# A change to a kernel

A Trainium2 kernel in Tile for eight cores. Each change is traced through the code before it is run; then its result is given, and at the end why.

## The inputs

From the reference program:

~~~python
kernel_name = 'mk_adj_resnorm_d2_adj_512_ea45e1'
~~~

The reference program's inputs, by name, type and shape, before any split over the cores:

~~~text
x: bfloat16 [3327, 512]
adj: bfloat16 [3327, 3327]
L0_gnn_W: bfloat16 [4, 512, 128]
L0_gnn_b: bfloat16 [4, 128]
L0_gnn_a_self: bfloat16 [4, 128]
L0_gnn_a_neigh: bfloat16 [4, 128]
L1_gnn_W_sa: bfloat16 [512, 512]
L1_gnn_a_sa: bfloat16 [1, 1024]
L1_gnn_W_gcnb: bfloat16 [512, 512]
L1_gnn_b_gcnb: bfloat16 [512]
L1_gnn_Wa: bfloat16 [1, 1024]
L1_gnn_ba: bfloat16 [1]
L1_gnn_Wb: bfloat16 [1, 1024]
L1_gnn_bb: bfloat16 [1]
~~~

## The kernel

This version passes the check below.

~~~python
from concourse import mybir
import concourse.bass as bass
from concourse.expressions import smin
from concourse.masks import make_identity
BF = mybir.dt.bfloat16
F32 = mybir.dt.float32
ALU = mybir.AluOpType
AF = mybir.ActivationFunctionType
ET = mybir.EngineType
GROUPS = [list(range(8))]
D = 512
H = 4
NR = 416
NJ = [128, 128, 128, 32]
OFF = [0, 128, 288, 256]
POOL_SLOTS = {0, 2, 4, 6, 9, 12, 14, 17, 19, 22}
def ti(s):
    return 3 * (s % 8) + s // 8 if s < 24 else s
def input_shard_spec():
    return {}
def kernel(tc, ins, outs):
    nc = tc.nc
    with tc.manual_schedule(engines={ET.PE, ET.Activation, ET.DVE, ET.Pool, ET.SP}):
        body(tc, nc, ins, outs[0])
def body(tc, nc, ins, out):
    x, adj = ins["x"], ins["adj"]
    pid = nc.partition_id()
    q0 = pid * 128
    ra = pid * 16 + 3072
    rb = smin(pid * 16 + 3200, 3311)
    ctx = []
    def open_pool(**k):
        p = tc.tile_pool(**k)
        ctx.append(p)
        return p.__enter__()
    cst = open_pool(name="cst", bufs=1)
    pp = open_pool(name="psum", bufs=8, space=bass.MemoryType.PSUM)
    work = open_pool(name="work", bufs=2)
    ppool = open_pool(name="ppool", bufs=10)
    def bank(dt=F32):
        return pp.tile([128, 512 if dt == F32 else 1024], dt, name="bank", tag="bank")
    warm = cst.tile([128, D], BF, name="warm")
    nc.vector.memset(warm[:], 0.0)
    A3 = cst.tile([128, 3328], BF, name="A3")
    nc.vector.memset(A3[:], 0.0)
    W0 = cst.tile([128, H, 4, 128], BF, name="W0")
    nc.scalar.dma_start(out=W0[:], in_=ins["L0_gnn_W"][:, :, :].rearrange("h (p c) o -> p h c o", c=4))
    sm = cst.tile([8, 128], BF, name="sm")
    brow = cst.tile([1, 2, D], BF, name="brow")
    Xo = cst.tile([128, 4, D], BF, name="Xo")
    nc.gpsimd.memset(Xo[:, 3, :], 0.0)
    xm = x[0:3072, :].rearrange("(j q) f -> q j f", j=3)
    am = adj[0:3072, :].rearrange("(j q) f -> q j f", j=3)
    nc.sync.dma_start(out=sm[0:4, :], in_=ins["L0_gnn_a_self"][:, :])
    nc.scalar.dma_start(out=sm[4:8, :], in_=ins["L0_gnn_a_neigh"][:, :])
    nc.sync.dma_start(out=Xo[:, 0:3, :], in_=xm[bass.ds(q0, 128), :, :])
    nc.sync.dma_start(out=Xo[0:16, 3, :], in_=x[bass.ds(ra, 16), :])
    nc.sync.dma_start(out=Xo[16:32, 3, :], in_=x[bass.ds(rb, 16), :])
    Ac = [cst.tile([128, 3, 1024 if cc < 3 else 256], BF, name=f"Ac{cc}", tag=f"big{cc}") for cc in range(4)]
    def load_a(eng, cc):
        lo, w = 1024 * cc, (1024 if cc < 3 else 255)
        eng.dma_start(out=Ac[cc][:, :, 0:w], in_=am[bass.ds(q0, 128), :, lo:lo + w])
    load_a(nc.sync, 0)
    nc.sync.dma_start(out=A3[0:16, 0:3327], in_=adj[bass.ds(ra, 16), :])
    nc.sync.dma_start(out=A3[16:32, 0:3327], in_=adj[bass.ds(rb, 16), :])
    nc.scalar.dma_start(out=brow[:, 0, :], in_=ins["L0_gnn_b"][:, :].rearrange("(a h) o -> a (h o)", a=1))
    ident = cst.tile([128, 128], BF, name="ident")
    make_identity(nc, ident[:])
    ones = cst.tile([128, 128], BF, name="ones")
    nc.vector.memset(ones[:], 1.0)
    def filler(k, n=512):
        bw = bank()
        for _ in range(k):
            nc.tensor.matmul(bw[:, 0:n], lhsT=warm[:, 0:128], rhs=warm[:, 0:n], start=True, stop=True)
    filler(12)
    mhalf = cst.tile([128, 1], F32, name="mhalf")
    nc.vector.memset(mhalf[:], -0.5)
    town = cst.tile([128, 4, H], F32, name="town")
    nc.vector.memset(town[:], 0.0)
    sown = cst.tile([128, 4, H], F32, name="sown")
    nc.vector.memset(sown[:], 0.0)
    A25 = cst.tile([128, 4, 128], BF, name="A25")
    nc.gpsimd.memset(A25[:], 0.0)
    def arow(s, j):
        if s == 25:
            return A25[:, j, :]
        if j == 3:
            return A3[:, 128 * s:128 * s + 128]
        return Ac[s // 8][:, j, 128 * (s % 8):128 * (s % 8) + 128]
    aT = cst.tile([128, 8], BF, name="aT")
    b = bank(BF)
    nc.tensor.transpose(b[:, 0:8], sm[:], ident[:8, :8])
    nc.vector.tensor_copy(aT[:], b[:, 0:8])
    def wT_mm(src):
        bs = []
        for h2 in range(2):
            b = bank(BF)
            for hi in range(2):
                for c in range(4):
                    nc.tensor.transpose(b[:, 512 * hi + 128 * c:512 * hi + 128 * c + 128], src(c, 2 * h2 + hi), ident[:])
            bs.append(b)
        return bs
    def wT_ev(bs, dst, engs):
        for h2, b in enumerate(bs):
            dv = dst[:, 2 * h2:2 * h2 + 2, :].rearrange("p a b -> p (a b)")
            if engs[h2] == 0:
                nc.vector.tensor_copy(dv, b[:])
            else:
                nc.scalar.copy(dv, b[:])
    W0T = cst.tile([128, 4, D], BF, name="W0T", tag="WT")
    wT_ev(wT_mm(lambda c, h: W0[:, h, c, :]), W0T, (0, 1))
    XT = cst.tile([128, 4, NR], BF, name="XT", tag="XT")
    for c2 in range(2):
        b = bank(BF)
        bv = b[:].rearrange("p (c n) -> p c n", c=2)
        for ci in range(2):
            for j in range(4):
                nc.tensor.transpose(bv[:, ci, OFF[j]:OFF[j] + NJ[j]], Xo[:, j, (2 * c2 + ci):D:4], ident[:, :NJ[j]])
        nc.vector.tensor_copy(XT[:, 2 * c2:2 * c2 + 2, :], bv[:, :, 0:NR])
    filler(2, 384)
    b = bank()
    Wa = cst.tile([128, 4, 8], BF, name="Wa")
    bv = b[:, 0:32].rearrange("p (c k) -> p c k", c=4)
    for h in range(H):
        for c in range(4):
            nc.tensor.matmul(bv[:, c, h:8:4], lhsT=W0T[:, h, 128 * c:128 * c + 128], rhs=aT[:, h:8:4], start=True, stop=True)
    nc.vector.tensor_copy(Wa[:], bv)
    tall = cst.tile([128, 26, H], F32, name="tall")
    FA = [cst.tile([128, 8 if j < 3 else 2, 516], BF, name=f"FA{j}", tag=f"fa{j}") for j in range(4)]
    AT = cst.tile([128, 26, NR], BF, name="AT")
    abank = {}
    def build_mm(s0):
        b = bank(BF)
        bv = b[:].rearrange("p (c n) -> p c n", c=2)
        for si in range(2):
            for j in range(4):
                nc.tensor.transpose(bv[:, si, OFF[j]:OFF[j] + NJ[j]], arow(s0 + si, j), ident[:, :NJ[j]])
        abank[s0] = bv
    def build_ev(s0, eng):
        if eng == 0:
            nc.vector.tensor_copy(AT[:, s0:s0 + 2, :], abank[s0][:, :, 0:NR])
        else:
            nc.scalar.copy(AT[:, s0:s0 + 2, :], abank[s0][:, :, 0:NR])
    filler(2, 384)
    with tc.collective(replica_groups=GROUPS, shared_outs=[tall[:]] + [f[:] for f in FA], sems=5) as cc:
        sem = cc.sems
        b = bank()
        for j in range(4):
            for c in range(4):
                nc.tensor.matmul(b[:NJ[j], 8 * j:8 * j + 8], lhsT=XT[:, c, OFF[j]:OFF[j] + NJ[j]], rhs=Wa[:, c, :],
                                 start=c == 0, stop=c == 3)
        nc.vector.tensor_copy(town[:, 0:3, :], b[:, 0:24].rearrange("p (j h) -> p j h", h=8)[:, :, 4:8])
        nc.vector.tensor_copy(town[0:32, 3, :], b[0:32, 28:32])
        nc.vector.memset(Ac[1][0:1, 0, 0:2], 0.0)
        inc = cc.remote_dma_broadcast_einops(
            tall[:, 0:24, :].rearrange("p (r j) h -> p r (j h)", j=3), town[:, 0:3, :].rearrange("p j h -> p (j h)"),
            remote_sem=sem[0], repeat="R p f -> S p R f")
        inc += cc.remote_dma_broadcast_einops(tall[:, 24, :], town[0:16, 3, :], remote_sem=sem[0], repeat="R p f -> S (R p) f")
        inc += cc.remote_dma_broadcast_einops(tall[:, 25, :], town[16:32, 3, :], remote_sem=sem[0], repeat="R p f -> S (R p) f")
        nc.vector.tensor_copy(sown[:, 0:3, :], b[:, 0:24].rearrange("p (j h) -> p j h", h=8)[:, :, 0:4])
        nc.vector.tensor_copy(sown[0:32, 3, :], b[0:32, 24:28])
        wown = cst.tile([128, 4, H], F32, name="wown")
        nc.scalar.activation(wown[:], town[:], AF.Exp)
        u = cst.tile([128, H, NR], BF, name="u", tag="u")
        sB = []
        def own_s(h):
            b = bank()
            for c in range(4):
                nc.tensor.matmul(b[:, 0:NR], lhsT=Wa[:, c, h:h + 1].to_broadcast([128, 128]), rhs=XT[:, c, :], start=c == 0, stop=c == 3)
            if h < 3:
                nc.scalar.activation(u[:, h, :], b[:, 0:NR], AF.Exp, scale=0.8)
            else:
                sB.append(b)
        finc = {}
        fbank = {}
        def feats_mm(j):
            n = NJ[j]
            b = bank()
            for c in range(4):
                nc.tensor.matmul(b[:n, :], lhsT=XT[:, c, OFF[j]:OFF[j] + n], rhs=W0[:, :, c, :], start=c == 0, stop=False)
            nc.tensor.matmul(b[:n, :], lhsT=ones[0:1, 0:n], rhs=brow[:, 0, :], start=False, stop=True)
            fbank[j] = b
        def feats(j):
            n = NJ[j]
            b = fbank[j]
            f = cst.tile([128, H, 129], BF, name=f"fo{j}", tag=f"fo{j}")
            nc.vector.tensor_tensor(f[:n, :, 0:128], b[:n, :].rearrange("p (h o) -> p h o", h=H),
                                    wown[:n, j, :].unsqueeze(2).to_broadcast([n, H, 128]), ALU.mult)
            nc.vector.tensor_copy(f[:n, :, 128:129], wown[:n, j, :].unsqueeze(2))
            fs = f[:].rearrange("p h o -> p (h o)")
            if j < 3:
                finc[j] = cc.remote_dma_broadcast_einops(FA[j][:], fs, remote_sem=sem[1 + j], repeat="R p f -> S p R f")
            else:
                i0 = cc.remote_dma_broadcast_einops(FA[3][:, 0, :], fs[0:16], remote_sem=sem[4], repeat="R p f -> S (R p) f")
                i0 += cc.remote_dma_broadcast_einops(FA[3][:, 1, :], fs[16:32], remote_sem=sem[4], repeat="R p f -> S (R p) f")
                finc[3] = i0
        own_s(0)
        own_s(3)
        own_s(1)
        cc.wait_inc(sem[0], inc, acquire=[tall[:]])
        nt8 = cst.tile([128, 26, H], F32, name="nt8")
        nc.vector.tensor_scalar(nt8[:], tall[:], -0.8, None, ALU.mult)
        v = cst.tile([128, 26, H], F32, name="v")
        nc.scalar.activation(v[:], nt8[:], AF.Exp)
        own_s(2)
        build_mm(0)
        load_a(nc.sync, 1)
        build_mm(2)
        feats_mm(0)
        build_mm(4)
        feats_mm(1)
        build_mm(6)
        feats_mm(2)
        feats_mm(3)
        acc = [bank() for _ in range(4)]
        accR = bank()
        def aslice(jn, h):
            q = 4 * jn + h
            return acc[q // 3], 129 * (q % 3)
        pend = []
        done = [0, 0]
        def flush():
            for (P, f) in pend:
                for h in range(H):
                    nc.tensor.matmul(accR[32 * h:32 * h + 32, 0:129], lhsT=P[:, h, OFF[3]:OFF[3] + 32], rhs=f[:, 129 * h:129 * h + 129],
                                     start=done[1] == 0, stop=done[1] == 25, tile_position=(0, 32 * h), skip_group_check=True)
                done[1] += 1
            pend.clear()
        def mm(s, P):
            f = FA[s // 8][:, s % 8, :]
            for jn in range(3):
                for h in range(H):
                    a, o = aslice(jn, h)
                    nc.tensor.matmul(a[:, o:o + 129], lhsT=P[:, h, OFF[jn]:OFF[jn] + 128], rhs=f[:, 129 * h:129 * h + 129],
                                     start=(done[0] == 0 and o == 0), stop=done[0] == 25, skip_group_check=True)
            done[0] += 1
            pend.append((P, f))
            if done[0] in (5, 10, 15, 20, 23, 26):
                flush()
        Ps, Pts, rrs = {}, {}, {}
        due = []
        WsT = cst.tile([128, 4, D], BF, name="WsT", tag="WT")
        Wsa = cst.tile([128, 4, D], BF, name="Wsa")
        aT1 = cst.tile([128, 24], BF, name="aT1")
        V = cst.tile([128, 4, 2], BF, name="V")
        def act_r(i):
            rrs[i] = work.tile([128, NR], F32, name="rr", bufs=3)
            nc.scalar.activation(rrs[i][:], sB[0][:, 0:NR], AF.Relu, bias=tall[:, ti(i), 3:4])
        def mask(i):
            P = ppool.tile([128, H, NR], BF, name="P", tag="P")
            eng = nc.gpsimd if i in POOL_SLOTS else nc.vector
            eng.tensor_tensor(P[:], Pts.pop(i)[:], AT[:, i, :].unsqueeze(1).to_broadcast([128, H, NR]), ALU.mult)
            Ps[i] = P
            due.append((i + (4 if i in POOL_SLOTS and i < 20 else 3 if i in POOL_SLOTS else 1), i))
            due.sort()
        def step(i):
            if i % 2 == 0 and i + 8 < 26:
                build_mm(i + 8)
            Pts[i] = work.tile([128, H, NR], BF, name="Pt", tag="Pt", bufs=4)
            if i + 1 < 26:
                act_r(i + 1)
            nc.scalar.activation(Pts[i][:, 3, :], rrs.pop(i)[:], AF.Exp, scale=0.8, bias=nt8[:, ti(i), 3:4])
            if i % 2 == 1 and i >= 3 and i + 5 < 26:
                build_ev(i + 5, 0 if i in (7, 13) else 1)
            for h in range(3):
                nc.vector.tensor_scalar(Pts[i][:, h, :], u[:, h, :], v[:, ti(i), h:h + 1], None, ALU.max)
            if i > 0:
                mask(i - 1)
            if i in (1, 2, 3):
                feats(i)
            for _ in range(2):
                if i >= 5 and due and due[0][0] <= i - 1:
                    s_ = due.pop(0)[1]
                    mm(s_, Ps.pop(s_))
            if i == 20:
                wsb.append(wT_mm(lambda c, o: Wsa[:, c, 128 * o:128 * o + 128]))
            if i == 24:
                b = bank(BF)
                nc.tensor.transpose(b[:, 0:24], sm1[:], ident[:24, :24])
                nc.scalar.copy(aT1[:], b[:, 0:24])
        wsb = []
        act_r(0)
        step(0)
        build_ev(0, 0)
        feats(0)
        nc.vector.memset(Ac[2][0:1, 0, 0:2], 0.0)
        load_a(nc.sync, 2)
        load_a(nc.sync, 3)
        build_ev(2, 1)
        step(1)
        build_ev(4, 1)
        step(2)
        build_ev(6, 1)
        step(3)
        for j in range(4):
            cc.wait_inc(sem[1 + j], finc[j], acquire=[FA[j][:]])
    nc.vector.memset(Wsa[0:1, 0, 0:2], 0.0)
    nc.sync.dma_start(out=Wsa[:], in_=ins["L1_gnn_W_sa"][:, :].rearrange("(c p) f -> p c f", p=128))
    Wg = cst.tile([128, 4, D], BF, name="Wg")
    nc.sync.dma_start(out=Wg[:], in_=ins["L1_gnn_W_gcnb"][:, :].rearrange("(c p) f -> p c f", p=128))
    sm1 = cst.tile([24, 128], BF, name="sm1")
    nc.sync.dma_start(out=sm1[0:8, :], in_=ins["L1_gnn_a_sa"][:, :].rearrange("a (c p) -> (a c) p", p=128))
    nc.sync.dma_start(out=sm1[8:16, :], in_=ins["L1_gnn_Wa"][:, :].rearrange("a (c p) -> (a c) p", p=128))
    nc.sync.dma_start(out=sm1[16:24, :], in_=ins["L1_gnn_Wb"][:, :].rearrange("a (c p) -> (a c) p", p=128))
    nc.sync.dma_start(out=brow[:, 1, :], in_=ins["L1_gnn_b_gcnb"][:].rearrange("(a f) -> a f", a=1))
    bab = cst.tile([1, 2], BF, name="bab")
    nc.sync.dma_start(out=bab[:, 0:1], in_=ins["L1_gnn_ba"][:].rearrange("(a f) -> a f", a=1))
    nc.sync.dma_start(out=bab[:, 1:2], in_=ins["L1_gnn_bb"][:].rearrange("(a f) -> a f", a=1))
    for i in range(4, 26):
        step(i)
        if i == 11:
            nc.gpsimd.tensor_copy(A25[:, 0:3, 0:112], Ac[3][:, :, 128:240])
            nc.gpsimd.tensor_copy(A25[:, 0:3, 113:128], Ac[3][:, :, 240:255])
            nc.gpsimd.tensor_copy(A25[0:32, 3, 0:112], A3[0:32, 3200:3312])
            nc.gpsimd.tensor_copy(A25[0:32, 3, 113:128], A3[0:32, 3312:3327])
    mask(25)
    wT_ev(wsb[0], WsT, (1, 1))
    for _, s in due:
        mm(s, Ps.pop(s))
    b = bank()
    bv = b[:, 0:8].rearrange("p (c k) -> p c k", c=4)
    for c in range(4):
        for oc in range(4):
            nc.tensor.matmul(bv[:, c, :], lhsT=WsT[:, oc, 128 * c:128 * c + 128], rhs=aT1[:, oc:8:4], start=oc == 0, stop=oc == 3)
    vbank = bv
    def ln_a(y, p, eps):
        st = work.tile([128, 6], F32, name="st")
        nc.vector.bn_stats(st[p, :], y)
        return st, y, p, eps
    def ln_b(q):
        st, y, p, eps = q
        mv = work.tile([128, 2], F32, name="mv", bufs=3)
        nc.vector.bn_aggr(mv[p, :], st[p, :])
        rstd = work.tile([128, 1], F32, name="rstd", bufs=3)
        ve = work.tile([128, 1], F32, name="ve")
        nc.vector.tensor_scalar(ve[p, :], mv[p, 1:2], eps, None, ALU.add)
        nc.gpsimd.tensor_tensor(rstd[p, :], ve[p, :], mhalf[p, :], ALU.pow)
        return y, p, mv, rstd
    def ln_c(q, dst):
        y, p, mv, rstd = q
        nc.vector.tensor_scalar(dst, y, mv[p, 0:1], rstd[p, :], ALU.subtract, ALU.mult)
    at = cst.tile([128, 4, D], BF, name="at")
    rzs = {}
    def norm_rz(j):
        rz = rzs[j] = work.tile([128, H], F32, name="rz", bufs=4)
        if j < 3:
            h = 0
            while h < H:
                a, o = aslice(j, h)
                k = min(H - h, 3 - o // 129)
                nc.vector.reciprocal(rz[:, h:h + k], a[:, o + 128:o + 129 * k:129])
                h += k
        else:
            nc.vector.reciprocal(rz[:, 0:1], accR[:, 128:129])
    def norm_at(j):
        rz = rzs[j]
        if j < 3:
            for h in range(H):
                a, o = aslice(j, h)
                if j == 0 and h == 3:
                    nc.vector.tensor_scalar(at[:, j, 128 * h:128 * h + 128], a[:, o:o + 128], rz[:, h:h + 1], 0.0, ALU.mult, ALU.max)
                else:
                    nc.scalar.activation(at[:, j, 128 * h:128 * h + 128], a[:, o:o + 128], AF.Relu, scale=rz[:, h:h + 1])
        else:
            for h in range(H):
                nc.scalar.activation(at[0:32, 3, 128 * h:128 * h + 128], accR[32 * h:32 * h + 32, 0:128], AF.Relu,
                                     scale=rz[32 * h:32 * h + 32, 0:1])
    x1 = cst.tile([128, 4, D], BF, name="x1")
    nc.gpsimd.memset(x1[:, 3, :], 0.0)
    x1T = cst.tile([128, 4, NR], BF, name="x1T", tag="XT")
    XA = [cst.tile([128, 8 if j < 3 else 2, D], BF, name=f"XA{j}", tag=f"big{j}") for j in range(4)]
    sro = cst.tile([128, 4], F32, name="sro")
    nc.gpsimd.memset(sro[:], 0.0)
    sra = cst.tile([128, 26], F32, name="sra")
    with tc.collective(replica_groups=GROUPS, shared_outs=[sra[:]] + [t[:] for t in XA], sems=6) as cc:
        sem = cc.sems
        xinc = {}
        def send_x(j, k=0):
            if j == 0:
                cs = slice(256 * k, 256 * k + 256)
                xinc[0, k] = cc.remote_dma_broadcast_einops(XA[0][:, :, cs], x1[:, 0, cs], remote_sem=sem[1 + 4 * k], repeat="R p f -> S p R f")
            elif j < 3:
                xinc[j] = cc.remote_dma_broadcast_einops(XA[j][:], x1[:, j, :], remote_sem=sem[1 + j], repeat="R p f -> S p R f")
            else:
                i0 = cc.remote_dma_broadcast_einops(XA[3][:, 0, :], x1[0:16, 3, :], remote_sem=sem[4], repeat="R p f -> S (R p) f")
                i0 += cc.remote_dma_broadcast_einops(XA[3][:, 1, :], x1[16:32, 3, :], remote_sem=sem[4], repeat="R p f -> S (R p) f")
                xinc[3] = i0
        bsr = bank()
        ys = {}
        def y_add(j):
            n = NJ[j]
            ys[j] = work.tile([128, D], BF, name="y", bufs=3)
            nc.vector.tensor_tensor(ys[j][:n, :], at[:n, j, :], Xo[:n, j, :], ALU.add)
        def bn(j):
            ys[j] = ln_a(ys[j][:NJ[j], :], slice(0, NJ[j]), 1e-5)
        def ag(j):
            ys[j] = ln_b(ys[j])
        def x_fin(j):
            n = NJ[j]
            ln_c(ys.pop(j), x1[:n, j, :])
            if j == 0:
                send_x(0, 0)
                send_x(0, 1)
            elif j == 1:
                send_x(1)
        def x_t(j):
            n = NJ[j]
            b = bank(BF)
            bv = b[:, 0:512].rearrange("p (c n) -> p c n", c=4)
            for c in range(4):
                nc.tensor.transpose(bv[:, c, 0:n], x1[:, j, 128 * c:128 * c + 128], ident[:, :n])
            nc.scalar.copy(x1T[:, :, OFF[j]:OFF[j] + n], bv[:, :, 0:n])
        def sr_mm(j):
            n = NJ[j]
            for c in range(4):
                nc.tensor.matmul(bsr[:n, j:j + 1], lhsT=x1T[:, c, OFF[j]:OFF[j] + n], rhs=V[:, c, 1:2], start=c == 0, stop=c == 3)
        norm_rz(0)
        norm_at(0)
        norm_rz(1)
        norm_at(1)
        nc.scalar.copy(V[:], vbank)
        y_add(0)
        bn(0)
        norm_rz(2)
        norm_at(2)
        norm_rz(3)
        norm_at(3)
        filler(4)
        y_add(1)
        ag(0)
        bn(1)
        x_fin(0)
        y_add(2)
        ag(1)
        x_t(0)
        filler(3)
        bn(2)
        x_fin(1)
        y_add(3)
        ag(2)
        x_t(1)
        sr_mm(0)
        filler(3)
        bn(3)
        x_fin(2)
        ag(3)
        x_t(2)
        sr_mm(1)
        filler(3)
        x_fin(3)
        x_t(3)
        sr_mm(2)
        sr_mm(3)
        for k in range(2):
            cc.wait_inc(sem[1 + 4 * k], xinc[0, k], acquire=[XA[0][:, :, 256 * k:256 * k + 256]])
        accT = [bank() for _ in range(4)]
        def a_half(half):
            for s in range(8):
                for c in (2 * half, 2 * half + 1):
                    nc.tensor.matmul(accT[c][:, 0:NR], lhsT=XA[0][:, s, 128 * c:128 * c + 128], rhs=AT[:, s, :], start=s == 0, stop=False)
        nc.vector.tensor_copy(sro[:, 0:3], bsr[:, 0:3])
        nc.vector.tensor_copy(sro[0:32, 3:4], bsr[0:32, 3:4])
        inc = cc.remote_dma_broadcast_einops(sra[:, 0:24].rearrange("p (r j) -> p r j", j=3), sro[:, 0:3], remote_sem=sem[0], repeat="R p f -> S p R f")
        inc += cc.remote_dma_broadcast_einops(sra[:, 24:25], sro[0:16, 3:4], remote_sem=sem[0], repeat="R p f -> S (R p) f")
        inc += cc.remote_dma_broadcast_einops(sra[:, 25:26], sro[16:32, 3:4], remote_sem=sem[0], repeat="R p f -> S (R p) f")
        send_x(2)
        send_x(3)
        slB = cst.tile([128, NR], F32, name="slB", tag="sB")
        esl = cst.tile([128, NR], BF, name="esl")
        b = bank()
        for c in range(4):
            nc.tensor.matmul(b[:, 0:NR], lhsT=V[:, c, 0:1].to_broadcast([128, 128]), rhs=x1T[:, c, :], start=c == 0, stop=c == 3)
        a_half(0)
        nc.scalar.activation(esl[:], b[:, 0:NR], AF.Exp, scale=-0.01)
        nc.vector.tensor_copy(slB[:], b[:, 0:NR])
        cc.wait_inc(sem[0], inc, acquire=[sra[:]])
        for j in range(1, 4):
            cc.wait_inc(sem[1 + j], xinc[j], acquire=[XA[j][:]])
    nsr = cst.tile([128, 26], F32, name="nsr")
    nc.vector.tensor_scalar(nsr[:], sra[:], -1.0, None, ALU.mult)
    esr = cst.tile([128, 26], F32, name="esr")
    nc.scalar.activation(esr[:], sra[:], AF.Exp, scale=-0.01)
    x1d = cst.tile([128, 4, D], BF, name="x1d")
    esum = cst.tile([128, NR], F32, name="esum")
    CH = ((0, 288, (0, 1, 3)), (288, NR, (2,)))
    es = []
    e1s = {}
    def e_act(g):
        s0, ns = 4 * g, min(4, 26 - 4 * g)
        e1s[g] = work.tile([128, H, NR], BF, name="E1", tag="Pt", bufs=4)
        for k in range(ns):
            t_ = ti(s0 + k)
            nc.scalar.activation(e1s[g][:, k, :], slB[:], AF.Exp, scale=-1.0, bias=nsr[:, t_:t_ + 1])
    def e_dve(g):
        s0, ns = 4 * g, min(4, 26 - 4 * g)
        E1 = e1s.pop(g)
        Eq = ppool.tile([128, H, NR], BF, name="Eq", tag="P")
        E2 = work.tile([128, H, NR], BF, name="E2", tag="Pt", bufs=4)
        for k in range(ns):
            t_ = ti(s0 + k)
            nc.vector.tensor_scalar(E2[:, k, :], esl[:], esr[:, t_:t_ + 1], None, ALU.mult)
        nc.vector.tensor_tensor(E1[:, 0:ns, :], E1[:, 0:ns, :], E2[:, 0:ns, :], ALU.min)
        nc.vector.tensor_tensor(Eq[:, 0:ns, :], E1[:, 0:ns, :], AT[:, s0:s0 + ns, :], ALU.mult)
        for k in range(ns):
            es.append(Eq[:, k, :])
            if s0 + k == 1:
                nc.gpsimd.tensor_tensor(esum[:], es[0], es[1], ALU.add)
            elif 1 < s0 + k < 19:
                nc.gpsimd.tensor_tensor(esum[:], esum[:], Eq[:, k, :], ALU.add)
    def xcol(s, c):
        return XA[s // 8][:, s % 8, 128 * c:128 * c + 128]
    tsT = cst.tile([128, 4, NR], BF, name="tsT", tag="u")
    uT = cst.tile([128, 4, NR], BF, name="uT")
    ab = cst.tile([128, 4, 2], F32, name="ab")
    gb = cst.tile([128, 4, D], BF, name="gb")
    rden = cst.tile([128, 4], F32, name="rden")
    ox = [None] * 4
    def gates(j):
        n = NJ[j]
        ns = slice(OFF[j], OFF[j] + n)
        b = bank()
        for c in range(4):
            nc.tensor.matmul(b[:n, 0:2], lhsT=tsT[:, c, ns], rhs=aT1[:, 8 + c:24:8], start=c == 0, stop=False)
        for c in range(4):
            nc.tensor.matmul(b[:n, 0:2], lhsT=x1T[:, c, ns], rhs=aT1[:, 12 + c:24:8], start=False, stop=False)
        nc.tensor.matmul(b[:n, 0:2], lhsT=ones[0:1, 0:n], rhs=bab[:], start=False, stop=True)
        nc.scalar.activation(ab[:n, j, :], b[:n, 0:2], AF.Tanh, scale=0.5)
        nc.vector.tensor_scalar(ab[:n, j, :], ab[:n, j, :], 0.5, 0.5, ALU.mult, ALU.add)
        g = bank()
        for c in range(4):
            nc.tensor.matmul(g[:n, :], lhsT=tsT[:, c, ns], rhs=Wg[:, c, :], start=c == 0, stop=False)
        nc.tensor.matmul(g[:n, :], lhsT=ones[0:1, 0:n], rhs=brow[:, 1, :], start=False, stop=True)
        nc.scalar.activation(gb[:n, j, :], g[:n, :], AF.Copy, scale=ab[:n, j, 1:2])
    def rda(j):
        n = NJ[j]
        nc.vector.tensor_tensor(rden[:n, j:j + 1], rden[:n, j:j + 1], ab[:n, j, 0:1], ALU.mult)
    def den(j):
        n = NJ[j]
        b = bank()
        nc.tensor.matmul(b[:n, 0:1], lhsT=esb[:, OFF[j]:OFF[j] + n], rhs=ones[:, 0:1], start=True, stop=True)
        nc.vector.tensor_scalar(rden[:n, j:j + 1], b[:n, 0:1], 1e-5, None, ALU.add)
        nc.vector.reciprocal(rden[:n, j:j + 1], rden[:n, j:j + 1])
    PIECES = {0: (0, 0, 128), 1: (1, 0, 128), 3: (3, 0, 32), 4: (2, 0, 64), 5: (2, 64, 64)}
    hhs, zs, lns = {}, {}, {}
    def hh_mm(k):
        j, p0, n = PIECES[k]
        hhs[k] = bank()
        for c in range(4):
            nc.tensor.matmul(hhs[k][p0:p0 + n, :], lhsT=uT[:, c, OFF[j] + p0:OFF[j] + p0 + n], rhs=Wsa[:, c, :], start=c == 0, stop=c == 3,
                             tile_position=(0, p0) if n == 64 else None)
    def o_z(k):
        j, p0, n = PIECES[k]
        p = slice(p0, p0 + n)
        z = work.tile([128, D], F32, name="z")
        nc.vector.scalar_tensor_tensor(z[p, :], hhs[k][p, :], rden[p, j:j + 1], gb[p, j, :], ALU.mult, ALU.add)
        sg = work.tile([128, D], BF, name="sg")
        nc.scalar.activation(sg[p, :], z[p, :], AF.Tanh, scale=0.5)
        zs[k] = sg
    def o_y(k):
        j, p0, n = PIECES[k]
        p = slice(p0, p0 + n)
        y = work.tile([128, D], BF, name="y", bufs=3)
        nc.vector.tensor_tensor(y[p, :], zs[k][p, :], x1d[p, j, :], ALU.add)
        lns[k] = ln_b(ln_a(y[p, :], p, 4e-5))
    oxt = {}
    def o_c(k):
        j, p0, n = PIECES[k]
        if j not in oxt:
            oxt[j] = cst.tile([128, D], BF, name=f"ox{j}", tag=f"fo{j}")
        ln_c(lns[k], oxt[j][p0:p0 + n, :])
    def agg(lo, hi, rhs, slots, accs):
        for s in slots:
            for c in range(4):
                nc.tensor.matmul(accs[c][:, 0:hi - lo], lhsT=xcol(s, c), rhs=rhs(s)[:, lo:hi], start=s == 0, stop=s == 25)
    def evac(dst, lo, hi, accs, engs):
        for c in range(4):
            if engs[c] == 0:
                nc.vector.tensor_copy(dst[:, c, lo:hi], accs[c][:, 0:hi - lo])
            else:
                nc.scalar.copy(dst[:, c, lo:hi], accs[c][:, 0:hi - lo])
    at_rhs = lambda s: AT[:, s, :]
    e_rhs = lambda s: es[s]
    a_half(1)
    for s in range(8, 26):
        for c in range(4):
            nc.tensor.matmul(accT[c][:, 0:NR], lhsT=xcol(s, c), rhs=AT[:, s, :], start=False, stop=s == 25)
    e_act(0)
    for g in range(7):
        if g < 6:
            e_act(g + 1)
        e_dve(g)
    nc.vector.tensor_scalar(x1d[:, 0:3, :], x1[:, 0:3, :], 2.0, None, ALU.mult)
    nc.vector.tensor_scalar(x1d[0:32, 3, :], x1[0:32, 3, :], 2.0, None, ALU.mult)
    evac(tsT, 0, NR, accT, (0, 1, 0, 1))
    esum2 = cst.tile([128, NR], F32, name="esum2")
    nc.vector.tensor_tensor(esum2[:], es[19], es[20], ALU.add)
    for k in range(21, 26):
        nc.vector.tensor_tensor(esum2[:], esum2[:], es[k], ALU.add)
    esb = cst.tile([128, NR], BF, name="esb")
    nc.vector.tensor_tensor(esb[:], esum2[:], esum[:], ALU.add)
    OA = [cst.tile([128, 8 if j < 3 else 2, D], BF, name=f"OA{j}", tag=f"fa{j}") for j in range(4)]
    om = out[0:3072, :].rearrange("(j r p) f -> j p r f", r=8, j=3, p=128)
    with tc.collective(replica_groups=GROUPS, shared_outs=[t[:] for t in OA], sems=5) as cc:
        sem = cc.sems
        def send_o(k):
            j, p0, n = PIECES[k]
            o = oxt[j]
            if j < 3:
                i0 = cc.remote_dma_broadcast_einops(OA[j][p0:p0 + n], o[p0:p0 + n], remote_sem=sem[min(k, 2) if k < 3 else k - 1], repeat="R p f -> S p R f")
                cc.wait_inc(sem[min(k, 2) if k < 3 else k - 1], i0, acquire=[OA[j][p0:p0 + n]])
                nc.sync.dma_start(out=om[j][p0:p0 + n], in_=OA[j][p0:p0 + n])
            else:
                i0 = cc.remote_dma_broadcast_einops(OA[3][:, 0, :], o[0:16], remote_sem=sem[2], repeat="R p f -> S (R p) f")
                i0 += cc.remote_dma_broadcast_einops(OA[3][:, 1, :], o[16:32], remote_sem=sem[2], repeat="R p f -> S (R p) f")
                cc.wait_inc(sem[2], i0, acquire=[OA[3][:]])
                nc.sync.dma_start(out=out[3072:3200, :], in_=OA[3][:, 0, :])
                nc.sync.dma_start(out=out[3200:3312, :], in_=OA[3][0:112, 1, :])
                nc.sync.dma_start(out=out[3312:3327, :], in_=OA[3][113:128, 1, :])
        def e_pass(lo, hi, slots, first=True):
            if first:
                accE.clear()
                accE.extend(bank() for _ in range(4))
            agg(lo, hi, e_rhs, slots, accE)
        accE = []
        e_pass(0, 128, range(26))
        evac(uT, 0, 128, accE, (0, 1, 0, 1))
        gates(0)
        hh_mm(0)
        gates(1)
        for j in range(4):
            den(j)
        rda(0)
        rda(1)
        o_z(0)
        o_y(0)
        o_c(0)
        send_o(0)
        e_pass(128, 288, range(26))
        evac(uT, 128, 288, accE, (0, 1, 0, 1))
        gates(3)
        hh_mm(1)
        o_z(1)
        o_y(1)
        rda(3)
        gates(2)
        hh_mm(3)
        o_c(1)
        send_o(1)
        rda(2)
        o_z(3)
        o_y(3)
        o_c(3)
        send_o(3)
        e_pass(288, 352, range(26))
        evac(uT, 288, 352, accE, (0, 1, 0, 1))
        e_pass(352, NR, range(8))
        hh_mm(4)
        e_pass(352, NR, range(8, 26), False)
        o_z(4)
        o_y(4)
        evac(uT, 352, NR, accE, (0, 1, 0, 1))
        hh_mm(5)
        o_c(4)
        send_o(4)
        o_z(5)
        o_y(5)
        o_c(5)
        send_o(5)
    for p in reversed(ctx):
        p.__exit__(None, None, None)
~~~

## The check

Each version is built for the chip and then run in the instruction-level simulator with its race detector on. The run must end, and the outputs must be finite and agree with the reference within bounds. A version can fail by a data race, a semaphore race, a deadlock, NaN or inf, wrong values, a read of memory that it has not written, or a refusal by the build. The simulator fills memory that was never written with NaN and refuses most reads of bytes that still belong to an earlier tile. Tile gives a tile its slot at its first write; tiles of one tag take their slots in the order in which the code first writes them, while other ready work may be reordered; a deadlock over slots is found when the kernel is built.

## Change 1, to the kernel above

~~~diff
--- before.py
+++ after.py
@@ -1,5 +1,6 @@
 from concourse import mybir
 import concourse.bass as bass
+from concourse import bass_isa
 from concourse.expressions import smin
 from concourse.masks import make_identity
 BF = mybir.dt.bfloat16
@@ -79,6 +80,9 @@
     nc.vector.memset(town[:], 0.0)
     sown = cst.tile([128, 4, H], F32, name="sown")
     nc.vector.memset(sown[:], 0.0)
+    fo = [cst.tile([128, H, 129], BF, name=f"fo{j}", tag=f"fo{j}") for j in range(4)]
+    for j in range(4):
+        nc.gpsimd.memset(fo[j][:, :, 128:129], 1.0)
     A25 = cst.tile([128, 4, 128], BF, name="A25")
     nc.gpsimd.memset(A25[:], 0.0)
     def arow(s, j):
@@ -159,8 +163,6 @@
         inc += cc.remote_dma_broadcast_einops(tall[:, 25, :], town[16:32, 3, :], remote_sem=sem[0], repeat="R p f -> S (R p) f")
         nc.vector.tensor_copy(sown[:, 0:3, :], b[:, 0:24].rearrange("p (j h) -> p j h", h=8)[:, :, 0:4])
         nc.vector.tensor_copy(sown[0:32, 3, :], b[0:32, 24:28])
-        wown = cst.tile([128, 4, H], F32, name="wown")
-        nc.scalar.activation(wown[:], town[:], AF.Exp)
         u = cst.tile([128, H, NR], BF, name="u", tag="u")
         sB = []
         def own_s(h):
@@ -183,10 +185,8 @@
         def feats(j):
             n = NJ[j]
             b = fbank[j]
-            f = cst.tile([128, H, 129], BF, name=f"fo{j}", tag=f"fo{j}")
-            nc.vector.tensor_tensor(f[:n, :, 0:128], b[:n, :].rearrange("p (h o) -> p h o", h=H),
-                                    wown[:n, j, :].unsqueeze(2).to_broadcast([n, H, 128]), ALU.mult)
-            nc.vector.tensor_copy(f[:n, :, 128:129], wown[:n, j, :].unsqueeze(2))
+            f = fo[j]
+            nc.vector.tensor_copy(f[:n, :, 0:128], b[:n, :].rearrange("p (h o) -> p h o", h=H))
             fs = f[:].rearrange("p h o -> p (h o)")
             if j < 3:
                 finc[j] = cc.remote_dma_broadcast_einops(FA[j][:], fs, remote_sem=sem[1 + j], repeat="R p f -> S p R f")
@@ -198,10 +198,12 @@
         own_s(3)
         own_s(1)
         cc.wait_inc(sem[0], inc, acquire=[tall[:]])
-        nt8 = cst.tile([128, 26, H], F32, name="nt8")
-        nc.vector.tensor_scalar(nt8[:], tall[:], -0.8, None, ALU.mult)
         v = cst.tile([128, 26, H], F32, name="v")
-        nc.scalar.activation(v[:], nt8[:], AF.Exp)
+        nc.scalar.activation(v[:], tall[:], AF.Exp, scale=-0.8)
+        wl = cst.tile([128, 26, H], F32, name="wl")
+        nc.scalar.activation(wl[:], tall[:], AF.Exp)
+        t2 = cst.tile([128, 26, H], F32, name="t2")
+        nc.vector.tensor_scalar(t2[:], tall[:], 0.2, None, ALU.mult)
         own_s(2)
         build_mm(0)
         load_a(nc.sync, 1)
@@ -259,11 +261,11 @@
             Pts[i] = work.tile([128, H, NR], BF, name="Pt", tag="Pt", bufs=4)
             if i + 1 < 26:
                 act_r(i + 1)
-            nc.scalar.activation(Pts[i][:, 3, :], rrs.pop(i)[:], AF.Exp, scale=0.8, bias=nt8[:, ti(i), 3:4])
+            nc.scalar.activation(Pts[i][:, 3, :], rrs.pop(i)[:], AF.Exp, scale=0.8, bias=t2[:, ti(i), 3:4])
             if i % 2 == 1 and i >= 3 and i + 5 < 26:
                 build_ev(i + 5, 0 if i in (7, 13) else 1)
             for h in range(3):
-                nc.vector.tensor_scalar(Pts[i][:, h, :], u[:, h, :], v[:, ti(i), h:h + 1], None, ALU.max)
+                nc.vector.tensor_scalar(Pts[i][:, h, :], u[:, h, :], v[:, ti(i), h:h + 1], wl[:, ti(i), h:h + 1], ALU.max, ALU.mult)
             if i > 0:
                 mask(i - 1)
             if i in (1, 2, 3):
@@ -306,8 +308,24 @@
     bab = cst.tile([1, 2], BF, name="bab")
     nc.sync.dma_start(out=bab[:, 0:1], in_=ins["L1_gnn_ba"][:].rearrange("(a f) -> a f", a=1))
     nc.sync.dma_start(out=bab[:, 1:2], in_=ins["L1_gnn_bb"][:].rearrange("(a f) -> a f", a=1))
+    flg = cst.tile([1, 1], mybir.dt.int32, name="flg")
     for i in range(4, 26):
         step(i)
+        if i == 6:
+            tmx = cst.tile([128, 2], F32, name="tmx")
+            nc.vector.tensor_reduce(tmx[:, 0:1], tall[:].rearrange("p a b -> p (a b)"), mybir.AxisListType.X, ALU.max, apply_absolute_value=True)
+            nc.vector.tensor_reduce(tmx[:, 1:2], sown[:].rearrange("p a b -> p (a b)"), mybir.AxisListType.X, ALU.max, apply_absolute_value=True)
+            tmb = cst.tile([128, 2], BF, name="tmb")
+            nc.vector.tensor_scalar(tmb[:], tmx[:], -1.0, None, ALU.is_gt)
+        if i == 8:
+            bq = bank()
+            for k in range(2):
+                nc.tensor.matmul(bq[0:1, 0:1], lhsT=tmb[:, k:k + 1], rhs=ones[:, 0:1], start=k == 0, stop=k == 1)
+            nc.vector.tensor_copy(flg[:], bq[0:1, 0:1])
+        if i == 13:
+            unsafe = nc.values_load(flg[0:1, 0:1], min_val=0, max_val=256)
+        if i == 23:
+            tc.mark_branch_hint_location("safe")
         if i == 11:
             nc.gpsimd.tensor_copy(A25[:, 0:3, 0:112], Ac[3][:, :, 128:240])
             nc.gpsimd.tensor_copy(A25[:, 0:3, 113:128], Ac[3][:, :, 240:255])
@@ -323,6 +341,46 @@
         for oc in range(4):
             nc.tensor.matmul(bv[:, c, :], lhsT=WsT[:, oc, 128 * c:128 * c + 128], rhs=aT1[:, oc:8:4], start=oc == 0, stop=oc == 3)
     vbank = bv
+    def true_max_attention():
+        sown_b = cst.tile([128, H, NR], F32, name="sown_b", tag="big0")
+        top = cst.tile([128, H, NR], F32, name="top", tag="big1")
+        tb = lambda s: tall[:, ti(s), :].unsqueeze(2).to_broadcast([128, H, NR])
+        for h in range(H):
+            b = bank()
+            for c in range(4):
+                nc.tensor.matmul(b[:, 0:NR], lhsT=Wa[:, c, h:h + 1].to_broadcast([128, 128]), rhs=XT[:, c, :], start=c == 0, stop=c == 3)
+            nc.scalar.copy(sown_b[:, h, :], b[:, 0:NR])
+        nc.gpsimd.memset(top[:], -3e38)
+        for s in range(26):
+            z = cst.tile([128, H, NR], F32, name="fz", tag="big2")
+            mk = ppool.tile([128, 2 * H, NR // 2], BF, name="fm", tag="P")[:].rearrange("p a b -> p (a b)").bitcast(F32)[:, 0:NR]
+            nc.gpsimd.tensor_scalar(mk, AT[:, s, :], 1e10, -1e10, ALU.mult, ALU.add)
+            nc.gpsimd.tensor_tensor(z[:], mk.unsqueeze(1).to_broadcast([128, H, NR]), tb(s), ALU.add)
+            nc.vector.tensor_tensor(top[:], top[:], z[:], ALU.max)
+        tmax = cst.tile([128, H, NR], F32, name="fz", tag="big2")
+        nc.gpsimd.partition_all_reduce(tmax[:].rearrange("p h n -> p (h n)"), top[:].rearrange("p h n -> p (h n)"), 128, bass_isa.ReduceOp.max)
+        nc.vector.tensor_tensor(top[:], tmax[:], sown_b[:], ALU.add)
+        nc.vector.scalar_tensor_tensor(top[:], top[:], 0.2, top[:], ALU.mult, ALU.max)
+        for s in range(26):
+            z = cst.tile([128, H, NR], F32, name="fz", tag="big2")
+            nc.vector.tensor_tensor(z[:], sown_b[:], tb(s), ALU.add)
+            nc.vector.scalar_tensor_tensor(z[:], z[:], 0.2, z[:], ALU.mult, ALU.max)
+            nc.vector.tensor_tensor(z[:], top[:], z[:], ALU.subtract)
+            nc.scalar.activation(z[:], z[:], AF.Relu)
+            P = ppool.tile([128, H, NR], BF, name="P", tag="P")
+            nc.scalar.activation(P[:], z[:], AF.Exp, scale=-1.0)
+            nc.gpsimd.tensor_tensor(P[:], P[:], AT[:, s, :].unsqueeze(1).to_broadcast([128, H, NR]), ALU.mult)
+            f = FA[s // 8][:, s % 8, :]
+            for jn in range(3):
+                for h in range(H):
+                    a, o = aslice(jn, h)
+                    nc.tensor.matmul(a[:, o:o + 129], lhsT=P[:, h, OFF[jn]:OFF[jn] + 128], rhs=f[:, 129 * h:129 * h + 129],
+                                     start=(s == 0 and o == 0), stop=s == 25, skip_group_check=True)
+            for h in range(H):
+                nc.tensor.matmul(accR[32 * h:32 * h + 32, 0:129], lhsT=P[:, h, OFF[3]:OFF[3] + 32], rhs=f[:, 129 * h:129 * h + 129],
+                                 start=s == 0, stop=s == 25, tile_position=(0, 32 * h), skip_group_check=True)
+    with tc.If(unsafe > 0, preferred_fallthrough_block=True, label="safe"):
+        true_max_attention()
     def ln_a(y, p, eps):
         st = work.tile([128, 6], F32, name="st")
         nc.vector.bn_stats(st[p, :], y)
~~~

### Trace

1. Hunks in order.
   - `bass_isa` is imported.
   - `fo` becomes four tiles made early (tags `fo0`–`fo3`), and Pool sets their column 128 to 1.0.
   - `wown` and its Exp go.
   - `feats` copies PSUM plainly into `fo[j]`.
   - `nt8` goes; `v`, `wl`, `t2` come from `tall`.
   - `step` uses `t2` as bias and `wl` as second scalar.
   - A flag is built at i == 6 and 8 (one extra `bank`), loaded at 13, hinted at 23.
   - `true_max_attention` runs under `tc.If`, on tags `big0`–`big2`, `P`, `bank`, and rewrites `acc` and `accR`.

2. Is every byte of `fo[j]` that is sent written? For j < 3, n = 128: columns 0–127 come from `nc.vector.tensor_copy(f[:n, :, 0:128], ...)` and column 128 from the memset. For j = 3 the sends read `fs[0:16]` and `fs[16:32]`, and n = 32. All are covered. `ox{j}` takes the same tag only in the last phase.

3. Is the arithmetic of the main path preserved? With s and t the two scores, the old product was max(e^{0.8s}, e^{-0.8t}) with e^t inside the features. Now e^t sits in `wl`, applied by `ALU.max, ALU.mult`. Head 3 gave e^{0.8relu(s+t)-0.8t}·e^t, which equals e^{0.8relu(s+t)+0.2t}, so `t2` = 0.2t is right. Column 128 then sums the same weights. The two pointer scalars `v` and `wl` are both F32, so they share one dtype, as the Trainium skill's VectorE page demands.

4. Removed names: `nt8` was read in `v` and `step`, `wown` in `feats` only; both uses are replaced. The new reads of `tall` follow `cc.wait_inc(sem[0], inc, acquire=[tall[:]])`, so the first read comes after the data.

5. Which way does the branch go? `tmx` holds maxima of absolute values, hence at least 0, and `tmb` tests `> -1.0`, giving 1.0 everywhere. The two matmuls give 128 + 128 = 256 in `bq[0:1, 0:1]`. `flg` is 256, at the edge of `max_val=256` but not above it. `unsafe > 0` holds on all eight cores, so the fallback always runs and its values decide the output.

6. Does `bq` find a bank? After step 8 the live banks are `acc` (4), `accR` (first flush at step 7: the pops are slots 1, 0, then 3, then 2, 5), `sB`, and the builds for 14 and 16. That is 8 of 8, so the matmul waits on PE for a release. The release of 14 is `build_ev(14)` in step 9 on ScalarE.

7. Can ScalarE get there while DVE stands at `nc.vector.tensor_copy(flg[:], ...)`? Ahead of it are `act_r(10)`, whose `rr` slot was freed by the Exp of step 7, and the Exp into `Pts[9]`, whose slot came from `Pts[5]`, masked on DVE in step 6. Bank 14 was filled by PE in step 6. None needs DVE work behind the flag copy or PE work behind `bq`. The wait is a stall and no cycle. `build_mm(18)` in step 10 then takes the slot freed by `bq`.

8. Banks near the branch: `acc` 4, `accR` 1 and `vbank` 1 stay live. `sB` was last read by `act_r(25)` in step 24, the `wsb` pair is emptied by `wT_ev`, and `aT1`'s bank by the copy in step 24. Two slots serve the four score banks, each emptied by `nc.scalar.copy(sown_b[:, h, :], ...)`.

9. Slot sizes: `sown_b`, `top`, `fz` take 4·416·4 = 6656 B; the `XA` tiles already set the tags at 8192 B. `fm` is 8·208·2 = 3328 B, equal to a `P` slot; as F32 that is 832 words, of which 416 are used. `Ac[0]`–`Ac[2]` were last read by transposes at slots up to 23. The next owners, `XA`, are first written after the branch, through the second collective's `shared_outs`.

10. SBUF total, in bytes per partition. The `cst` tiles add up to about 146,700, `work` to about 27,950 (Pt 13,312, rr 4,992, y/z/sg 9,216, small ones about 430), `ppool` is 33,280: about 207,930 before. Growth is `wl` 416 less `wown` 64, plus 3·32 for `tmx`, `tmb`, `flg`: 448. The sum of about 208,380 stays below about 212,800, by about 4.4 KB. The scratch of `partition_all_reduce`, if any, is not printed.

11. Fallback, first pass. s = 0: `mk` is A·1e10 − 1e10, exactly 0 on an edge and −1e10 elsewhere, if adjacency is 0/1. Pool adds t and DVE takes the max into `top`, started at −3e38. `fz` has one slot, so Pool's next `z` waits for DVE's read. A middle trip, s = 13, pairs `AT[:, 13, :]` with `tall[:, 16, :]`, since ti(13) = 3·5 + 1, as in `act_r`. The last, s = 25, uses slot 25 and the `A25` rows; its unused partition is zero, so −1e10.

12. The reduce over 128 partitions gives `tmax` per column; adding `sown_b` and applying max(0.2z, z) gives the largest edge score, because the leaky slope is monotone. The second loop forms exp(−relu(top − z))·A, at most 1 and exactly 1 at the largest edge. No column with an edge has a zero sum. Nothing overflows, and normalisation removes `top`.

13. Accumulators: does old content survive? At s = 0 every bank's o == 0 group has `start=True`, which by the Trainium skill's PSUM page clears the whole bank's bits on the written quadrants. The groups at 129 and 258 then overwrite. `accR` starts once per quadrant. `f = FA[s // 8][:, s % 8, :]` matches `mm`. The reads in `norm_rz` come after the branch.

14. Operand rules: no Pool instruction in the fallback touches PSUM; `sown_b` is evacuated by ScalarE first. `XT` and `Wa` still stand, since `x1T` (tag `XT`) is first written later. `scalar_tensor_tensor(top, top, 0.2, top)` reads both inputs from one partition start. The in-place `P` multiply is element by element. The builder's handling of `partition_all_reduce` and of the hint label is not printed.

15. Weighing: no fault was reached. The riskiest new access is the `bq` bank taken with all eight live, closed by `build_ev(14)` on ScalarE in step 9; next is the reuse of `big0`–`big2` before remote `XA` writes, ordered by the tags and the second collective. What remains is the unseen reduce instruction and the 0/1 assumption. The forecast is that the forced fallback will give agreeing values.

Verdict before the run: it passes the check (chance of passing: 77 in 100).

### Result

The version deadlocked.

~~~text
concourse.bass_interp.DeadlockException: Deadlock detected!
Tile bank_1223 (needed by I-1220, BassTileConditionalBlock from kernel.py::382) is waiting for a slot of tag 'bank' (without tag= or offset=, a tile's tag is its name) of pool 'psum' (bufs=8); only 6 of that tag's slots are held (by bank_1203, bank_371, bank_372, bank_373, bank_374, bank_375), but this control-flow block can't start until as many are free as its body uses.
If the tiles on a line above must be live at the same time, raise bufs= for their tag or give some of them another tag.
Core 0, ins I-2008, InstMemset from kernel.py::427 deadlocked waiting for instruction I-1220, BassTileConditionalBlock from kernel.py::382 to start in instruction I-2008
Core 0, ins I-2015, InstMemset from kernel.py::431 deadlocked waiting for instruction I-2008, InstMemset from kernel.py::427 to start in instruction I-2015
Core 0, ins I-2017, InstRemoteDMABroadcastHostgenTriggerAnt from kernel.py::433 deadlocked waiting for instruction I-1247, InstMemset from kernel.py::353 to start in instruction I-2017
Core 0, ins I-2017, InstRemoteDMABroadcastHostgenTriggerAnt from kernel.py::433 deadlocked waiting for instruction I-2015, InstMemset from kernel.py::431 to start in instruction I-2017
Core 0, ins I-2017, InstRemoteDMABroadcastHostgenTriggerAnt from kernel.py::433 deadlocked waiting for instruction I-1983, InstTensorTensor from kernel.py::366 to start in instruction I-2017
Core 0, ins I-2017, InstRemoteDMABroadcastHostgenTriggerAnt from kernel.py::433 deadlocked waiting for instruction I-1228, InstTensorCopy from kernel.py::352 to start in instruction I-2017
Core 0, ins I-2018, InstRegisterAlu from kernel.py::433 deadlocked waiting for instruction I-2017, InstRemoteDMABroadcastHostgenTriggerAnt from kernel.py::433 to start in instruction I-2018
Core 0, ins I-2021, InstReciprocal from kernel.py::409 deadlocked waiting for instruction I-1992, InstMatmult from kernel.py::377 to complete in instruction I-2021
[cut]
~~~

## Trying a fix

The message says the conditional block I-1220 cannot start: `bank` has 8 slots, 6 are held, and the block needs its body's whole use free at entry. Held are bank_371 to bank_375, which match `acc` (4) and `accR` (1), and bank_1203, likely `vbank`. Both `acc` and `vbank` are read after the branch, so the 2 free slots never grow. The added `b = bank()` inside `for h in range(H)` makes four tiles; rotation through two slots is not granted at the block's entrance. The Pool memset I-2008 and the later sends queue behind the block. The body must need at most two banks: one `b` made before the loop serves all heads, ordered by matmul and copy. Copying `V` early would free one slot. The loops repeat the pattern with `fz`, `fm` and `P`, so these are hoisted too.

~~~diff
--- before.py
+++ after.py
@@ -346,27 +346,26 @@
         top = cst.tile([128, H, NR], F32, name="top", tag="big1")
         tb = lambda s: tall[:, ti(s), :].unsqueeze(2).to_broadcast([128, H, NR])
+        b = bank()
         for h in range(H):
-            b = bank()
             for c in range(4):
                 nc.tensor.matmul(b[:, 0:NR], lhsT=Wa[:, c, h:h + 1].to_broadcast([128, 128]), rhs=XT[:, c, :], start=c == 0, stop=c == 3)
             nc.scalar.copy(sown_b[:, h, :], b[:, 0:NR])
         nc.gpsimd.memset(top[:], -3e38)
+        z = cst.tile([128, H, NR], F32, name="fz", tag="big2")
+        mk = ppool.tile([128, 2 * H, NR // 2], BF, name="fm", tag="P")[:].rearrange("p a b -> p (a b)").bitcast(F32)[:, 0:NR]
         for s in range(26):
-            z = cst.tile([128, H, NR], F32, name="fz", tag="big2")
-            mk = ppool.tile([128, 2 * H, NR // 2], BF, name="fm", tag="P")[:].rearrange("p a b -> p (a b)").bitcast(F32)[:, 0:NR]
             nc.gpsimd.tensor_scalar(mk, AT[:, s, :], 1e10, -1e10, ALU.mult, ALU.add)
             nc.gpsimd.tensor_tensor(z[:], mk.unsqueeze(1).to_broadcast([128, H, NR]), tb(s), ALU.add)
             nc.vector.tensor_tensor(top[:], top[:], z[:], ALU.max)
-        tmax = cst.tile([128, H, NR], F32, name="fz", tag="big2")
+        tmax = z
         nc.gpsimd.partition_all_reduce(tmax[:].rearrange("p h n -> p (h n)"), top[:].rearrange("p h n -> p (h n)"), 128, bass_isa.ReduceOp.max)
         nc.vector.tensor_tensor(top[:], tmax[:], sown_b[:], ALU.add)
         nc.vector.scalar_tensor_tensor(top[:], top[:], 0.2, top[:], ALU.mult, ALU.max)
+        P = ppool.tile([128, H, NR], BF, name="P", tag="P")
         for s in range(26):
-            z = cst.tile([128, H, NR], F32, name="fz", tag="big2")
             nc.vector.tensor_tensor(z[:], sown_b[:], tb(s), ALU.add)
             nc.vector.scalar_tensor_tensor(z[:], z[:], 0.2, z[:], ALU.mult, ALU.max)
             nc.vector.tensor_tensor(z[:], top[:], z[:], ALU.subtract)
             nc.scalar.activation(z[:], z[:], AF.Relu)
-            P = ppool.tile([128, H, NR], BF, name="P", tag="P")
             nc.scalar.activation(P[:], z[:], AF.Exp, scale=-1.0)
             nc.gpsimd.tensor_tensor(P[:], P[:], AT[:, s, :].unsqueeze(1).to_broadcast([128, H, NR]), ALU.mult)
~~~

The body now makes one `bank` tile against two free slots, one tile on each of `big0`, `big1` and `big2`, and two on `P`, whose 10 slots are all released before the branch. Reuse within a tile is ordered by its reads and writes, and no space is added. The remaining risk is a fault that the deadlock hid: the first run of the branch's arithmetic, `partition_all_reduce`, its scratch space, or the later reuse of the `big` tags by remote writes. Chance of passing: 77 in 100.

The patched version passed the check.

The run confirms that the body starts and that the forced branch gives agreeing values; the patched version was not run on a chip. One `b` cures the fault. Hoisting `fm` and `P` adds more order than the message asks for: `P` gives up its rotation over the slots of its tag, so a later Exp waits for the matmuls on the earlier `P`. `fz` had one slot anyway. The need for these hoists is not proven.

## Why change 1 failed

The deciding rule comes from the message: a control-flow block "can't start until as many are free as its body uses". The body's need, with four new `bank` tiles, one per head, exceeded the two free banks, and the holders' later readers, `norm_rz`, `norm_at` and `nc.scalar.copy(V[:], vbank)`, stand behind the block. Before the change there was no `tc.If`, so each new bank could wait by itself for one release.

On a chip. The build stops while the instructions are being ordered, so no program exists and nothing reaches a chip.

The trace in hindsight. Step 8 went wrong. Its count of the live banks was right, but it closed with "Two slots serve the four score banks, each emptied by `nc.scalar.copy(sown_b[:, h, :], ...)`". That assumed straight-line rotation, where a later tile waits inside the block for an earlier one's release. A Tile `If` is scheduled as one discrete unit, and the slots for its new tiles have to be free before it starts. Comparing four `bank()` calls in the body with two free slots, and noting that every holder is still to be read after the join, would have raised the question.

Step 15 inherits the error. It ranks `bq` as the riskiest access, though `bq` stands outside the block and ordinary waiting serves it; the patched version keeps that code.

To carry over. When a conditional body allocates tiles of a tag whose other tiles stay live across the join, compare the slots the body may occupy with those free at its start. Reuse inside the body cannot be assumed to shrink that need unless the code writes fewer tiles.
